# A change to a kernel

A Trainium2 kernel in raw Bass. Each change is traced through the code before it is run; then its result is given, and at the end why.

## The inputs

From the reference program:

~~~python
kernel_name = 'mk_dlrm_tower_d1_rec_r8_7f5029'
~~~

The reference program's inputs, by name, type and shape:

~~~text
dense_ctx: float32 [512, 16]
ids: int32 [512, 39]
tbl_0: float32 [125000, 32]
tbl_1: float32 [1000, 32]
tbl_2: float32 [1250, 32]
tbl_3: float32 [1000, 32]
tbl_4: float32 [1250, 32]
tbl_5: float32 [1250, 32]
tbl_6: float32 [12500, 32]
tbl_7: float32 [1250, 32]
tbl_8: float32 [1250, 32]
tbl_9: float32 [125000, 32]
tbl_10: float32 [1250, 32]
tbl_11: float32 [12500, 32]
tbl_12: float32 [1250, 32]
tbl_13: float32 [12500, 32]
tbl_14: float32 [12500, 32]
tbl_15: float32 [125000, 32]
tbl_16: float32 [1250, 32]
tbl_17: float32 [1000, 32]
tbl_18: float32 [125000, 32]
tbl_19: float32 [125000, 32]
tbl_20: float32 [1250, 32]
tbl_21: float32 [1250, 32]
tbl_22: float32 [12500, 32]
tbl_23: float32 [1250, 32]
tbl_24: float32 [1000, 32]
tbl_25: float32 [12500, 32]
tbl_26: float32 [1000, 32]
tbl_27: float32 [12500, 32]
tbl_28: float32 [1000, 32]
tbl_29: float32 [125000, 32]
tbl_30: float32 [1000, 32]
tbl_31: float32 [12500, 32]
tbl_32: float32 [1250, 32]
tbl_33: float32 [1250, 32]
tbl_34: float32 [1000, 32]
tbl_35: float32 [1250, 32]
tbl_36: float32 [12500, 32]
tbl_37: float32 [12500, 32]
tbl_38: float32 [1000, 32]
W_top1: float32 [757, 512]
b_top1: float32 [512]
W_top2: float32 [512, 256]
b_top2: float32 [256]
W_top3: float32 [256, 1]
L0_rec_w: float32 [32, 741, 32]
~~~

## The kernel

This version passes the check below.

~~~python
import concourse.bass as bass
from concourse import mybir
from contextlib import ExitStack
F = 39
D = 32
B = 512
P = 128
BT = B // P
Q = P // D
NBLK = (F + Q - 1) // Q
ROWS = [125000, 1000, 1250, 1000, 1250, 1250, 12500, 1250, 1250, 125000, 1250, 12500, 1250, 12500, 12500, 125000, 1250,
        1000, 125000, 125000, 1250, 1250, 12500, 1250, 1000, 12500, 1000, 12500, 1000, 125000, 1000, 12500, 1250, 1250,
        1000, 1250, 12500, 12500, 1000]
KH = 125
NHOT = 2
HOT = sorted(range(F), key=lambda f: ROWS[f])[:Q * NHOT]
ORDER = HOT + [f for f in range(F) if f not in HOT]
J = [max(ROWS[ORDER[Q * n + q]] for q in range(Q)) // KH for n in range(NHOT)]
JMAX = max(J)
NPAIR = F * (F - 1) // 2
DENSE = 16
H1, H2 = 512, 256
def pair_index(i, j):
    return i * F - i * (i + 1) // 2 + (j - i - 1)
def plan():
    chunks = []
    for f in range(F):
        n = f // Q
        cross = [(m, [(f, tuple(range(Q)))]) for m in range(n)]
        for m in range(0, n - 1, 2):
            chunks.append((f, cross[m:m + 2]))
        if n % 2:
            if f % 2:
                chunks.append((f, [(n - 1, [(f - 1, tuple(range(Q)))]), cross[n - 1]]))
            elif f == F - 1:
                chunks.append((f, [cross[n - 1], (n, [(Q * n + 1, (0,)), (Q * n + 2, (1,)), (Q * n, (2,))])]))
        if f % Q == Q - 1:
            a = Q * n
            chunks.append((f, [(n, [(a + 1, (0, 2, 3))]), (n, [(a + 2, (0,)), (a, (3,)), (a + 3, (2,))])]))
    return chunks
CHUNKS = plan()
TILES = [t for _, tiles in CHUNKS for t in tiles]
PARTS = [(m, f, qs) for m, parts in TILES for f, qs in parts]
NT, NW = len(TILES), len(PARTS)
FIRST_TILE = [sum(len(t) for _, t in CHUNKS[:k]) for k in range(len(CHUNKS) + 1)]
FIRST_PART = [sum(len(p) for _, t in CHUNKS[:k] for _, p in t) for k in range(len(CHUNKS) + 1)]
PIECE = 16
NPIECE = (NW + PIECE - 1) // PIECE
WC = PIECE * P // Q
ROWS_T = P // Q
KT = (NT + ROWS_T - 1) // ROWS_T
NBATCH = (NT + Q - 1) // Q
TBUF, PRODS, WRING, EHL, NAT = 3, 5, 3, 3, 3
FLUSH = (3, 5)
def z_row(t, q):
    return t // ROWS_T, D * (t % Q) + Q * ((t % ROWS_T) // Q) + q
def batch_of(t):
    return t // Q
def last_chunk_of(batch):
    last = min(Q * batch + Q, NT) - 1
    return next(k for k in range(len(CHUNKS)) if FIRST_TILE[k + 1] > last)
def steps():
    out = [("table", 0), ("weights", 0)]
    for n in range(NHOT):
        stacks = [("feature", Q * (n - 1) + q) for q in range(Q)] if n else []
        if n + 1 < NHOT:
            out += [("table", n + 1), ("weights", n + 1)]
        for j in range(J[n]):
            if stacks and j % 2 == 0:
                out.append(stacks.pop(0))
            out.append(("slice", n, j))
        out += stacks + [("picked", n)]
    out += [("weights", i) for i in range(NHOT, 3)]
    piece = 3
    layer1 = [(done, (use, m)) for use, done in enumerate(FLUSH) for m in range(H1 // P)]
    next_layer1 = 0
    first_use = [next((k for k, c in enumerate(CHUNKS) if any(g == f for _, p in c[1] for g, _ in p)), len(CHUNKS))
                 for f in range(F)]
    need = [min(first_use[f:]) for f in range(F)]
    split, stack = Q * NHOT, Q * (NHOT - 1)
    def stacked():
        nonlocal stack
        out.append(("feature", stack))
        stack += 1
        if stack > Q * NHOT and (stack % Q == 0 or stack == F):
            out.append(("block", (stack - 1) // Q))
    for k in range(len(CHUNKS)):
        while split < F and need[split] <= k + AHEAD_SPLIT:
            if split - stack >= EHL - 1:
                stacked()
            else:
                out.append(("split", split))
                split += 1
        while stack < F and need[stack] <= k + AHEAD_STACK:
            stacked()
        while piece < NPIECE and FIRST_PART[k] >= PIECE * (piece - 3) + 4:
            out.append(("weights", piece))
            piece += 1
        out.append(("chunk", k))
        if layer1 and k >= max(last_chunk_of(layer1[0][0] * ROWS_T // Q - 1) + 5, next_layer1):
            out.append(("layer1", *layer1.pop(0)[1]))
            next_layer1 = k + LAYER1_GAP
    for _, unit in layer1:
        out.append(("layer1", *unit))
    return out
LAYER1_GAP = 3
LEAD = 8
AHEAD_SPLIT, AHEAD_STACK = 5, 2
STEPS = steps()
SPARE = [s for s in STEPS if s[0] in ("feature", "block", "layer1")]
USE = {s: n for n, s in enumerate(SPARE)}
def tower(nc, dense_t, ids_t, tables, hot_ids, hot_rows, pick_c, w_dense, w1_z, w1_dense, b1_t, w2_t, b2_t, w3_t, ident_c, select_c, out):
    fp32 = mybir.dt.float32
    fp32r = mybir.dt.float32r
    bf16 = mybir.dt.bfloat16
    fp16 = mybir.dt.float16
    int32 = mybir.dt.int32
    ALU = mybir.AluOpType
    ACT = mybir.ActivationFunctionType
    w_split = nc.dram_tensor("w_split", (NPIECE, 2, P, WC), fp32, kind="Internal").ap()
    ctx = ExitStack()
    with ctx:
        def sb(name, shape, dt=fp32):
            return ctx.enter_context(nc.sbuf_tensor(name, shape, dt))
        def sem(name):
            return ctx.enter_context(nc.semaphore(name))
        ids = sb("ids_sb", [P, (F - Q * NHOT) * BT], mybir.dt.int32)
        e_nat = sb("e_nat", [P, NAT, BT, Q, D])
        e_parts = sb("e_parts", [P, EHL, BT, 2, 2, D], fp32r)
        e_stack_hot = sb("e_stack_hot", [P, Q * NHOT, B], fp32r)
        e_blk = sb("e_blk", [P, NBLK, B])
        w_raw = sb("w_raw", [P, 2, WC])
        w_parts = sb("w_parts", [P, 2, 2, WC], fp32r)
        w_ring = sb("w_ring", [P, WRING, PIECE, P], fp32r)
        prod = sb("prod", [P, PRODS, 2, B])
        z = sb("z", [P, KT, B])
        w1 = sb("w1", [P, KT, H1])
        w1d = sb("w1d", [DENSE, H1])
        dense = sb("dense", [DENSE, B])
        w2 = sb("w2", [P, H1 // P, H2])
        w3 = sb("w3", [P, H2 // P])
        b1 = sb("b1", [P, H1 // P])
        b2 = sb("b2", [P, H2 // P])
        h1 = sb("h1", [P, H1 // P, B])
        h2 = prod[:, 0]
        y = prod[0:1, 1, 0, :]
        ident = sb("ident", [P, P])
        select = sb("select", [P, 2 * D - Q])
        ident_r = sb("ident_r", [P, P], fp32r)
        with ExitStack() as early:
            def early_sb(name, shape, dt):
                return early.enter_context(nc.sbuf_tensor(name, shape, dt))
            table = early_sb("table", [KH, NHOT, Q, JMAX, D], fp32)
            table_parts = early_sb("table_parts", [KH, 2, 3, Q, JMAX, D], bf16)
            hot_ids_in = early_sb("hot_ids_in", [KH, 2, Q * B], int32)
            hot_ids_16 = early_sb("hot_ids_16", [KH, 2, Q * B], fp16)
            row_of = early_sb("row_of", [KH, NHOT * JMAX], fp32)
            pick_in = early_sb("pick_in", [P, 2, P], fp32)
            pick = early_sb("pick", [P, 2, P], fp32r)
            e_high_t = early_sb("e_high_t", [P, B], fp32r)
            e_low_t = early_sb("e_low_t", [P, B], fp32r)
        e_stack_late = sb("e_stack_late", [P, F - Q * NHOT, B], fp32r)
        onehot = z[0:KH].rearrange("p a b -> p (a b)").bitcast(bf16).rearrange("p (a b) -> p a b", a=KT // 2)
        def e_stack(f):
            return e_stack_hot[:, f, :] if f < Q * NHOT else e_stack_late[:, f - Q * NHOT, :]
        t_ps = [ctx.enter_context(nc.psum_tensor(f"t_ps{i}", [P, 2, B], fp32)) for i in range(TBUF)]
        z_ps = ctx.enter_context(nc.psum_tensor("z_ps", [P, B], fp32))
        spare = ctx.enter_context(nc.psum_tensor("spare", [P, B], fp32))
        h1_ps = [t_ps[m // 2][:, m % 2, :] for m in range(H1 // P)]
        h2_ps = [t_ps[2][:, m, :] for m in range(H2 // P)]
        y_ps = z_ps[0:1, :]
        ids_in = sem("ids_in")
        consts_in = sem("consts_in")
        top_in = sem("top_in")
        table_in = [sem(f"table_in{n}") for n in range(NHOT)]
        hot_ids_arrived = [sem(f"hot_ids_arrived{n}") for n in range(2)]
        pick_ready = sem("pick_ready")
        table_high = sem("table_high")
        table_rest = sem("table_rest")
        table_mid = sem("table_mid")
        table_low = sem("table_low")
        hot_ids_ready = sem("hot_ids_ready")
        onehot_ready = sem("onehot_ready")
        onehot_used = sem("onehot_used")
        picked_out = sem("picked_out")
        hot_high = sem("hot_high")
        hot_low = sem("hot_low")
        gathered = [sem(f"gathered{f}") for f in range(F)]
        pad_zeroed = sem("pad_zeroed")
        e_high = sem("e_high")
        e_low = sem("e_low")
        spare_filled = sem("spare_filled")
        spare_out = sem("spare_out")
        w_raw_in = [sem(f"w_raw_in{i}") for i in range(2)]
        w_high = sem("w_high")
        w_low = sem("w_low")
        w_saved = sem("w_saved")
        w_loaded = [sem(f"w_loaded{i}") for i in range(WRING)]
        t_ready = sem("t_ready")
        prod_ready = sem("prod_ready")
        summed = sem("summed")
        z_out = sem("z_out")
        h1_sum = sem("h1_sum")
        h1_added = sem("h1_added")
        h1_ready = sem("h1_ready")
        h2_sum = sem("h2_sum")
        h2_ready = sem("h2_ready")
        y_sum = sem("y_sum")
        y_ready = sem("y_ready")
        y_stored = sem("y_stored")
        def rows_twice(f):
            rows = e_nat[:, f // Q % NAT, :, f % Q, :]
            return bass.AP(rows.tensor, rows.offset, [rows.ap[0], rows.ap[1], [0, 2], rows.ap[2]])
        block = ctx.enter_context(nc.Block())
        @block.gpsimd
        def _(pool):
            nc.gpsimd.memset(e_blk[P - D:P, NBLK - 1, :], 0.0).then_inc(pad_zeroed, 1)
            pool.wait_ge(ids_in, 16)
            def gather(f):
                if f % Q == 0 and f // Q >= NAT + NHOT:
                    pool.wait_ge(spare_filled, USE["block", f // Q - NAT] + 1)
                for bt in range(BT):
                    at = (f - Q * NHOT) * BT + bt
                    pool.indirect_dma_start(
                        out=e_nat[:, f // Q % NAT, bt, f % Q, :], out_offset=None, in_=tables[ORDER[f]],
                        in_offset=bass.IndirectOffsetOnAxis(ap=ids[:, at:at + 1], axis=0),
                    ).then_inc(gathered[f], 16)
            for f in range(Q * NHOT, Q * NHOT + LEAD):
                gather(f)
            for step in STEPS:
                if step[0] == "split" and step[1] + LEAD < F and step[1] + LEAD >= Q * NHOT + LEAD:
                    gather(step[1] + LEAD)
                elif step[0] == "weights":
                    i = step[1]
                    pool.wait_ge(w_high, i + 1)
                    nc.gpsimd.tensor_tensor(w_parts[:, i % 2, 1, :], w_raw[:, i % 2, :],
                                            w_parts[:, i % 2, 0, :].bitcast(fp32), ALU.subtract).then_inc(w_low, 1)
        @block.sync
        def _(sp):
            def raw(i):
                if i >= 2:
                    sp.wait_ge(w_high, i - 1)
                    sp.wait_ge(w_low, i - 1)
                sp.dma_start(w_raw[:, i % 2, :], w_dense[i]).then_inc(w_raw_in[i % 2], 16)
            def hot(n):
                if n >= 2:
                    sp.wait_ge(hot_ids_ready, n - 1)
                every = hot_ids[n]
                every = bass.AP(every.tensor, every.offset, [[0, KH], [1, Q * B]])
                sp.dma_start(hot_ids_in[:, n % 2, :], every).then_inc(hot_ids_arrived[n % 2], 16)
                for q in range(Q):
                    rows = tables[ORDER[Q * n + q]].rearrange("(p j) x -> p j x", p=KH)
                    sp.dma_start(table[:, n, q, 0:rows.shape[1], :], rows).then_inc(table_in[n], 16)
            sp.dma_start(ids[:], ids_t).then_inc(ids_in, 16)
            hot(0)
            raw(0)
            sp.dma_start(row_of[:], hot_rows).then_inc(consts_in, 16)
            sp.dma_start(pick_in[:], pick_c).then_inc(consts_in, 16)
            sp.dma_start(ident[:], ident_c).then_inc(consts_in, 16)
            sp.dma_start(select[:], select_c).then_inc(consts_in, 16)
            for n in range(1, NHOT):
                hot(n)
            raw(1)
            for i in range(NPIECE):
                sp.wait_ge(w_high, i + 1)
                sp.wait_ge(w_low, i + 1)
                sp.dma_start(w_split[i].rearrange("s p x -> p s x"),
                             w_parts[:, i % 2].bitcast(fp32)).then_inc(w_saved, 16)
                if i + 2 < NPIECE:
                    raw(i + 2)
                sp.wait_ge(w_saved, 16 * (i + 1))
                if i >= WRING:
                    last = PIECE * (i - WRING + 1)
                    sp.wait_ge(t_ready, next(k for k in range(len(CHUNKS)) if FIRST_PART[k + 1] >= last) + 1)
                for s in range(2):
                    piece = w_split[i, s]
                    twice = bass.AP(piece.tensor, piece.offset, [[0, 2], [Q * WC, D], [1, Q * WC]])
                    sp.dma_start(w_ring[2 * D * s:2 * D * (s + 1), i % WRING].bitcast(fp32).rearrange("p a b -> p (a b)"),
                                 twice).then_inc(w_loaded[i % WRING], 16)
                if i == 2:
                    sp.dma_start(w1[:], w1_z).then_inc(top_in, 16)
                    sp.dma_start(w1d[:], w1_dense).then_inc(top_in, 16)
                    sp.dma_start(dense[:], dense_t).then_inc(top_in, 16)
                    sp.dma_start(w2[:], w2_t).then_inc(top_in, 16)
                    sp.dma_start(w3[:], w3_t).then_inc(top_in, 16)
                    sp.dma_start(b1[:], b1_t).then_inc(top_in, 16)
                    sp.dma_start(b2[:], b2_t).then_inc(top_in, 16)
            sp.wait_ge(y_ready, 1)
            sp.dma_start(out.rearrange("b o -> o b"), y).then_inc(y_stored, 16)
            sp.wait_ge(y_stored, 16)
        @block.scalar
        def _(act):
            z_taken = 0
            top_waited = False
            def take_z():
                nonlocal z_taken
                last = min(ROWS_T // Q * (z_taken + 1), NBATCH)
                act.wait_ge(summed, last)
                nc.scalar.copy(z[:, z_taken, :], z_ps[:]).then_inc(z_out, 1)
                z_taken += 1
            for step in STEPS:
                if step[0] == "weights":
                    i = step[1]
                    act.wait_ge(w_raw_in[i % 2], 16 * (i // 2 + 1))
                    if i >= 2:
                        act.wait_ge(w_saved, 16 * (i - 1))
                    nc.scalar.copy(w_parts[:, i % 2, 0, :], w_raw[:, i % 2, :]).then_inc(w_high, 1)
                elif step[0] == "split":
                    f = step[1]
                    act.wait_ge(gathered[f], 16 * BT)
                    if f >= Q * NHOT + EHL:
                        act.wait_ge(spare_filled, USE["feature", f - EHL] + 1)
                    nc.scalar.copy(e_parts[:, f % EHL, :, :, 0, :], rows_twice(f)).then_inc(e_high, 1)
                elif step[0] == "feature":
                    f = step[1]
                    act.wait_ge(spare_filled, USE[step] + 1)
                    nc.scalar.copy(e_stack(f), spare[:]).then_inc(spare_out, 1)
                elif step[0] == "table":
                    n = step[1]
                    act.wait_ge(table_in[n], 16 * Q)
                    if n >= 2:
                        act.wait_ge(onehot_used, sum(J[:n - 1]))
                    part = [table_parts[:, n % 2, i, :, 0:J[n], :] for i in range(3)]
                    nc.scalar.copy(part[0], table[:, n, :, 0:J[n], :]).then_inc(table_high, 1)
                    act.wait_ge(table_rest, n + 1)
                    nc.scalar.copy(part[1], table[:, n, :, 0:J[n], :]).then_inc(table_mid, 1)
                elif step[0] == "picked":
                    n = step[1]
                    act.wait_ge(onehot_used, sum(J[:n + 1]))
                    nc.scalar.copy(e_blk[:, n, :], z_ps[:]).then_inc(picked_out, 1)
                    act.wait_ge(picked_out, n + 1)
                    if n:
                        act.wait_ge(spare_filled, USE["feature", Q * n - 1] + 1)
                    nc.scalar.copy(e_high_t[:], e_blk[:, n, :]).then_inc(hot_high, 1)
                elif step[0] == "block":
                    n = step[1]
                    rows = min(F - Q * n, Q) * D
                    act.wait_ge(spare_filled, USE[step] + 1)
                    nc.scalar.copy(e_blk[0:rows, n, :], spare[0:rows, :]).then_inc(spare_out, 1)
                elif step[0] == "layer1" and step[1] == 0:
                    m = step[2]
                    if not top_waited:
                        act.wait_ge(top_in, 16 * 7)
                        top_waited = True
                    act.wait_ge(spare_filled, USE[step] + 1)
                    nc.scalar.activation(h1[:, m, :], spare[:], ACT.Identity, bias=b1[:, m:m + 1]).then_inc(spare_out, 1)
                elif step[0] == "chunk":
                    if z_taken < KT - 1 and step[1] >= last_chunk_of(ROWS_T // Q * (z_taken + 1) - 1) + 3:
                        take_z()
            while z_taken < KT:
                take_z()
            for m in range(H1 // P):
                act.wait_ge(h1_added, m + 1)
                nc.scalar.activation(h1[:, m, :], h1[:, m, :], ACT.Relu).then_inc(h1_ready, 1)
            for m in range(H2 // P):
                act.wait_ge(h2_sum, m + 1)
                nc.scalar.activation(h2[:, m, :], h2_ps[m], ACT.Relu, bias=b2[:, m:m + 1]).then_inc(h2_ready, 1)
            act.wait_ge(y_sum, 1)
            nc.scalar.copy(y, y_ps).then_inc(y_ready, 1)
        @block.vector
        def _(dve):
            dve.wait_ge(pad_zeroed, 1)
            dve.wait_ge(consts_in, 16 * 4)
            nc.vector.tensor_copy(ident_r[:], ident[:])
            nc.vector.tensor_copy(pick[:], pick_in[:]).then_inc(pick_ready, 1)
            for step in STEPS:
                if step[0] == "table":
                    n = step[1]
                    dve.wait_ge(hot_ids_arrived[n % 2], 16 * (n // 2 + 1))
                    nc.vector.tensor_copy(hot_ids_16[:, n % 2, :], hot_ids_in[:, n % 2, :]).then_inc(hot_ids_ready, 1)
                    part = [table_parts[:, n % 2, i, :, 0:J[n], :] for i in range(3)]
                    rest = table[:, n, :, 0:J[n], :]
                    dve.wait_ge(table_high, n + 1)
                    nc.vector.tensor_tensor(rest, rest, part[0], ALU.subtract).then_inc(table_rest, 1)
                    dve.wait_ge(table_mid, n + 1)
                    nc.vector.tensor_tensor(part[2], rest, part[1], ALU.subtract).then_inc(table_low, 1)
                elif step[0] == "slice":
                    n, j = step[1:]
                    dve.wait_ge(hot_ids_ready, n + 1)
                    at = sum(J[:n]) + j
                    if at >= KT // 2:
                        dve.wait_ge(onehot_used, at - KT // 2 + 1)
                    nc.vector.tensor_scalar(onehot[:, at % (KT // 2), :], hot_ids_16[:, n % 2, :],
                                            row_of[:, n * JMAX + j:n * JMAX + j + 1], None,
                                            ALU.is_equal).then_inc(onehot_ready, 1)
                elif step[0] == "picked":
                    n = step[1]
                    dve.wait_ge(hot_high, n + 1)
                    nc.vector.tensor_tensor(e_low_t[:], e_blk[:, n, :], e_high_t[:].bitcast(fp32),
                                            ALU.subtract).then_inc(hot_low, 1)
                elif step[0] == "split":
                    f = step[1]
                    dve.wait_ge(e_high, f - Q * NHOT + 1)
                    nc.vector.tensor_tensor(e_parts[:, f % EHL, :, :, 1, :], rows_twice(f),
                                            e_parts[:, f % EHL, :, :, 0, :].bitcast(fp32), ALU.subtract).then_inc(e_low, 1)
                elif step[0] == "chunk":
                    k = step[1]
                    tiles = CHUNKS[k][1]
                    first, n = tiles[0][0], len(tiles)
                    by = e_blk[:, first:first + 2, :]
                    if tiles[-1][0] == first:
                        by = e_blk[:, first:first + 1, :].to_broadcast([P, n, B])
                    dve.wait_ge(t_ready, k + 1)
                    if tiles[-1][0] < NHOT:
                        dve.wait_ge(picked_out, tiles[-1][0] + 1)
                    else:
                        dve.wait_ge(spare_out, USE["block", tiles[-1][0]] + 1)
                    if k >= PRODS:
                        dve.wait_ge(summed, batch_of(FIRST_TILE[k - PRODS + 1] - 1) + 1)
                    nc.vector.tensor_tensor(prod[:, k % PRODS, 0:n, :], t_ps[k % TBUF][:, 0:n, :], by,
                                            ALU.mult).then_inc(prod_ready, 1)
                elif step[0] == "layer1" and step[1] == 1:
                    m = step[2]
                    dve.wait_ge(spare_filled, USE[step] + 1)
                    nc.vector.tensor_tensor(h1[:, m, :], spare[:], h1[:, m, :], ALU.add).then_inc(spare_out, 1)
            for m in range(H1 // P):
                dve.wait_ge(h1_sum, m + 1)
                nc.vector.tensor_tensor(h1[:, m, :], h1_ps[m], h1[:, m, :], ALU.add).then_inc(h1_added, 1)
        @block.tensor
        def _(pe):
            batches = 0
            def sums(upto):
                nonlocal batches
                while batches < NBATCH and last_chunk_of(batches) < upto:
                    b = batches
                    pe.wait_ge(prod_ready, last_chunk_of(b) + 1)
                    per = ROWS_T // Q
                    if b == 0:
                        pe.wait_ge(picked_out, NHOT)
                    elif b % per == 0:
                        pe.wait_ge(z_out, b // per)
                    for t in range(Q * b, min(Q * b + Q, NT)):
                        k = next(k for k in range(len(CHUNKS)) if FIRST_TILE[k + 1] > t)
                        g, at = t % Q, Q * (b % per)
                        last = nc.tensor.matmul(z_ps[D * g:D * (g + 1), :], select[:, D - Q - at:2 * D - Q - at],
                                                prod[:, k % PRODS, t - FIRST_TILE[k], :],
                                                start=(b % per == 0), stop=(b % per == per - 1 or t + Q >= NT))
                    last.then_inc(summed, 1)
                    batches += 1
            def spare_free(step):
                if USE[step]:
                    pe.wait_ge(spare_out, USE[step])
            stacks = 0
            pe.wait_ge(pick_ready, 1)
            top_waited = False
            for step in STEPS:
                if step[0] == "slice":
                    n, j = step[1:]
                    pe.wait_ge(table_low, n + 1)
                    if n and j == 0:
                        pe.wait_ge(picked_out, n)
                    at = sum(J[:n]) + j
                    pe.wait_ge(onehot_ready, at + 1)
                    for i in range(3):
                        for q in range(Q):
                            last = nc.tensor.matmul(z_ps[D * q:D * (q + 1), :], table_parts[:, n % 2, i, q, j, :],
                                                    onehot[:, at % (KT // 2), q * B:(q + 1) * B],
                                                    start=(j == 0 and i == 0), stop=(j == J[n] - 1 and i == 2))
                    last.then_inc(onehot_used, 1)
                elif step[0] == "feature" and step[1] < Q * NHOT:
                    f = step[1]
                    pe.wait_ge(hot_low, f // Q + 1)
                    spare_free(step)
                    rows = slice(D * (f % Q), D * (f % Q + 1))
                    nc.tensor.matmul(spare[:], pick[rows, 0, :], e_high_t[rows, :], start=True, stop=False)
                    nc.tensor.matmul(spare[:], pick[rows, 1, :], e_low_t[rows, :], start=False,
                                     stop=True).then_inc(spare_filled, 1)
                elif step[0] == "feature":
                    f = step[1]
                    pe.wait_ge(e_low, f - Q * NHOT + 1)
                    spare_free(step)
                    for bt in range(BT):
                        parts = e_parts[:, f % EHL, bt].rearrange("p r s x -> p (r s x)")
                        last = nc.tensor.matmul(spare[:, bt * P:(bt + 1) * P], parts, ident_r[:], start=True, stop=True)
                    last.then_inc(spare_filled, 1)
                elif step[0] == "block":
                    n = step[1]
                    fs = min(F - Q * n, Q)
                    spare_free(step)
                    for bt in range(BT):
                        last = nc.tensor.transpose(spare[0:fs * D, bt * P:(bt + 1) * P],
                                                   e_nat[:, n % NAT, bt, 0:fs, :].rearrange("p f x -> p (f x)"), ident[:])
                    last.then_inc(spare_filled, 1)
                elif step[0] == "layer1":
                    use, m = step[1:]
                    cols = slice(m * P, (m + 1) * P)
                    if not top_waited:
                        pe.wait_ge(top_in, 16 * 7)
                        top_waited = True
                    spare_free(step)
                    pe.wait_ge(z_out, FLUSH[use])
                    kts = range(FLUSH[use - 1] if use else 0, FLUSH[use])
                    if use == 0:
                        nc.tensor.matmul(spare[:], w1d[:, cols], dense[:], start=True, stop=False)
                    for kt in kts:
                        last = nc.tensor.matmul(spare[:], w1[:, kt, cols], z[:, kt, :],
                                                start=(use > 0 and kt == kts[0]), stop=(kt == kts[-1]))
                    last.then_inc(spare_filled, 1)
                elif step[0] == "chunk":
                    k = step[1]
                    sums(k - TBUF + 1)
                    if k >= TBUF:
                        pe.wait_ge(prod_ready, k - TBUF + 1)
                    part = FIRST_PART[k]
                    for n, (m, parts) in enumerate(CHUNKS[k][1]):
                        for at, (f, qs) in enumerate(parts):
                            i = part // PIECE
                            if part % PIECE == 0:
                                pe.wait_ge(w_loaded[i % WRING], 32 * (i // WRING + 1))
                            if USE["feature", f] + 1 > stacks:
                                stacks = USE["feature", f] + 1
                                pe.wait_ge(spare_out, stacks)
                            last = nc.tensor.matmul(t_ps[k % TBUF][:, n, :], w_ring[:, i % WRING, part % PIECE, :],
                                                    e_stack(f), start=(at == 0), stop=(at == len(parts) - 1))
                            part += 1
                    last.then_inc(t_ready, 1)
            sums(len(CHUNKS))
            pe.wait_ge(z_out, KT)
            for m in range(H1 // P):
                for kt in range(FLUSH[-1], KT):
                    last = nc.tensor.matmul(h1_ps[m], w1[:, kt, m * P:(m + 1) * P], z[:, kt, :],
                                            start=(kt == FLUSH[-1]), stop=(kt == KT - 1))
                last.then_inc(h1_sum, 1)
            for kt in range(H1 // P):
                pe.wait_ge(h1_ready, kt + 1)
                for m in range(H2 // P):
                    last = nc.tensor.matmul(h2_ps[m], w2[:, kt, m * P:(m + 1) * P], h1[:, kt, :],
                                            start=(kt == 0), stop=(kt == H1 // P - 1))
                    if kt == H1 // P - 1:
                        last.then_inc(h2_sum, 1)
            for m in range(H2 // P):
                pe.wait_ge(h2_ready, m + 1)
                last = nc.tensor.matmul(y_ps, w3[:, m:m + 1], h2[:, m, :], start=(m == 0), stop=(m == H2 // P - 1))
            last.then_inc(y_sum, 1)
def lay_out(inputs):
    import numpy as np
    def array(name):
        return np.ascontiguousarray(inputs[name])
    arrays = {f"tbl_{f}": array(f"tbl_{f}") for f in range(F)}
    ids = array("ids")[:, ORDER]
    arrays["hot_ids"] = np.ascontiguousarray(ids.T[:Q * NHOT].reshape(NHOT, Q * B))
    arrays["ids"] = np.ascontiguousarray(ids.reshape(BT, P, F).transpose(1, 2, 0)[:, Q * NHOT:].reshape(P, -1))
    arrays["dense"] = np.ascontiguousarray(array("dense_ctx").T)
    w = array("L0_rec_w")
    parts = np.zeros((D, NPIECE * PIECE, Q, D), w.dtype)
    for n, (m, f, qs) in enumerate(PARTS):
        for q in qs:
            a, b = ORDER[f], ORDER[Q * m + q]
            parts[:, n, q, :] = w[:, pair_index(b, a), :] if b < a else w[:, pair_index(a, b), :].T
    arrays["w"] = np.ascontiguousarray(parts.reshape(D, NPIECE, Q * WC).transpose(1, 0, 2).reshape(NPIECE, P, WC))
    w1 = array("W_top1")
    w1_z = np.zeros((P, KT, H1), w1.dtype)
    for t, (m, parts_) in enumerate(TILES):
        kt = z_row(t, 0)[0]
        for f, qs in parts_:
            for q in qs:
                a, b = ORDER[f], ORDER[Q * m + q]
                w1_z[z_row(t, q)[1], kt] = w1[pair_index(min(a, b), max(a, b))]
    arrays["w1_z"] = w1_z
    arrays["w1_dense"] = np.ascontiguousarray(w1[NPAIR:])
    arrays["b1"] = np.ascontiguousarray(array("b_top1").reshape(H1 // P, P).T)
    arrays["w2"] = np.ascontiguousarray(array("W_top2").reshape(H1 // P, P, H2).transpose(1, 0, 2))
    arrays["b2"] = np.ascontiguousarray(array("b_top2").reshape(H2 // P, P).T)
    arrays["w3"] = np.ascontiguousarray(array("W_top3").reshape(H2 // P, P).T)
    arrays["ident"] = np.eye(P, dtype=np.float32)
    select = np.zeros((P, 2 * D - Q), np.float32)
    for q in range(Q):
        select[D * q:D * (q + 1), D - Q + q] = 1.0
    arrays["select"] = select
    row_of = np.zeros((KH, NHOT, JMAX), np.float32)
    for n in range(NHOT):
        row_of[:, n, :J[n]] = np.arange(KH * J[n]).reshape(KH, J[n])
    arrays["hot_rows"] = row_of.reshape(KH, NHOT * JMAX)
    pick = np.zeros((Q, D, 2, 2, 2, D), np.float32)
    for s in range(2):
        for x in range(D):
            pick[:, x, s, :, s, x] = 1.0
    arrays["pick"] = pick.reshape(P, 2, P)
    return arrays
def kernel(**inputs):
    import concourse.bacc as _bacc
    from concourse import mybir as _mybir
    from concourse.bass_utils import run_bass_kernel_spmd as _run
    nc = _bacc.Bacc("TRN2", target_bir_lowering=False, num_devices=1)
    arrays = {f"in_{name}": a for name, a in lay_out(inputs).items()}
    aps = {name: nc.dram_tensor(name, a.shape, _mybir.dt.from_np(a.dtype), kind="ExternalInput").ap()
           for name, a in arrays.items()}
    out = nc.dram_tensor("out_y", (B, 1), _mybir.dt.float32, kind="ExternalOutput").ap()
    tower(nc, aps["in_dense"], aps["in_ids"], [aps[f"in_tbl_{f}"] for f in range(F)],
          aps["in_hot_ids"], aps["in_hot_rows"], aps["in_pick"], aps["in_w"], aps["in_w1_z"],
          aps["in_w1_dense"], aps["in_b1"], aps["in_w2"], aps["in_b2"], aps["in_w3"], aps["in_ident"],
          aps["in_select"], out)
    r = _run(nc, [arrays], core_ids=[0])
    return r.results[0]["out_y"]
~~~

## The check

Each version is built for the chip and then run in the instruction-level simulator with its race detector on. The run must end, and the outputs must be finite and agree with the reference within bounds. A version can fail by a data race, a semaphore race, a deadlock, NaN or inf, wrong values, a read of memory that it has not written, or a refusal by the build. The simulator fills memory that was never written with NaN and refuses most reads of bytes that still belong to an earlier tile. The race detector takes semaphore waits and drains, with what follows from them, as order. Queue order serves between TensorE's matmuls and transposes, except in the row-tile case below; on another engine it does not order a compute instruction's write after an earlier compute instruction's read, whatever the distance. It also counts as data races, when nothing orders them, two engines on one PSUM bank and 32-partition quadrant, reads included; two matmuls from different row tiles of one tiling mode into one bank and quadrant; and two Pool instructions in which different Q7 cores both read or both write the same 16 partitions, the cores being counted from each operand's start partition. A wait on an engine's compute instruction covers its earlier compute instructions. Most reads of SBUF or PSUM bytes last written under another tensor's name are refused, padding included.

## Change 1, to the kernel above

~~~diff
--- before.py
+++ after.py
@@ -50,7 +50,8 @@
 ROWS_T = P // Q
 KT = (NT + ROWS_T - 1) // ROWS_T
 NBATCH = (NT + Q - 1) // Q
-TBUF, PRODS, WRING, EHL, NAT = 3, 5, 3, 3, 3
+TBUF, WRING, EHL, NAT = 3, 3, 3, 3
+PRODS = 7
 FLUSH = (3, 5)
 def z_row(t, q):
     return t // ROWS_T, D * (t % Q) + Q * ((t % ROWS_T) // Q) + q
@@ -61,6 +62,7 @@
     return next(k for k in range(len(CHUNKS)) if FIRST_TILE[k + 1] > last)
 def steps():
     out = [("table", 0), ("weights", 0)]
+    piece = NHOT
     for n in range(NHOT):
         stacks = [("feature", Q * (n - 1) + q) for q in range(Q)] if n else []
         if n + 1 < NHOT:
@@ -69,9 +71,11 @@
             if stacks and j % 2 == 0:
                 out.append(stacks.pop(0))
             out.append(("slice", n, j))
+            if piece < NPIECE and (n or j >= W_FROM):
+                out.append(("weights", piece))
+                piece += 1
         out += stacks + [("picked", n)]
-    out += [("weights", i) for i in range(NHOT, 3)]
-    piece = 3
+    out += [("weights", i) for i in range(piece, NPIECE)]
     layer1 = [(done, (use, m)) for use, done in enumerate(FLUSH) for m in range(H1 // P)]
     next_layer1 = 0
     first_use = [next((k for k, c in enumerate(CHUNKS) if any(g == f for _, p in c[1] for g, _ in p)), len(CHUNKS))
@@ -93,9 +97,6 @@
                 split += 1
         while stack < F and need[stack] <= k + AHEAD_STACK:
             stacked()
-        while piece < NPIECE and FIRST_PART[k] >= PIECE * (piece - 3) + 4:
-            out.append(("weights", piece))
-            piece += 1
         out.append(("chunk", k))
         if layer1 and k >= max(last_chunk_of(layer1[0][0] * ROWS_T // Q - 1) + 5, next_layer1):
             out.append(("layer1", *layer1.pop(0)[1]))
@@ -104,8 +105,10 @@
         out.append(("layer1", *unit))
     return out
 LAYER1_GAP = 3
-LEAD = 8
-AHEAD_SPLIT, AHEAD_STACK = 5, 2
+W_FROM = 2
+WBUF = 4
+AHEAD_SPLIT = 5
+AHEAD_STACK = 2
 STEPS = steps()
 SPARE = [s for s in STEPS if s[0] in ("feature", "block", "layer1")]
 USE = {s: n for n, s in enumerate(SPARE)}
@@ -129,8 +132,6 @@
         e_parts = sb("e_parts", [P, EHL, BT, 2, 2, D], fp32r)
         e_stack_hot = sb("e_stack_hot", [P, Q * NHOT, B], fp32r)
         e_blk = sb("e_blk", [P, NBLK, B])
-        w_raw = sb("w_raw", [P, 2, WC])
-        w_parts = sb("w_parts", [P, 2, 2, WC], fp32r)
         w_ring = sb("w_ring", [P, WRING, PIECE, P], fp32r)
         prod = sb("prod", [P, PRODS, 2, B])
         z = sb("z", [P, KT, B])
@@ -150,9 +151,10 @@
         with ExitStack() as early:
             def early_sb(name, shape, dt):
                 return early.enter_context(nc.sbuf_tensor(name, shape, dt))
+            w_raw = early_sb("w_raw", [P, WBUF, WC], fp32)
+            w_parts = early_sb("w_parts", [P, WBUF, 2, WC], fp32r)
             table = early_sb("table", [KH, NHOT, Q, JMAX, D], fp32)
             table_parts = early_sb("table_parts", [KH, 2, 3, Q, JMAX, D], bf16)
-            hot_ids_in = early_sb("hot_ids_in", [KH, 2, Q * B], int32)
             hot_ids_16 = early_sb("hot_ids_16", [KH, 2, Q * B], fp16)
             row_of = early_sb("row_of", [KH, NHOT * JMAX], fp32)
             pick_in = early_sb("pick_in", [P, 2, P], fp32)
@@ -160,6 +162,7 @@
             e_high_t = early_sb("e_high_t", [P, B], fp32r)
             e_low_t = early_sb("e_low_t", [P, B], fp32r)
         e_stack_late = sb("e_stack_late", [P, F - Q * NHOT, B], fp32r)
+        hot_ids_in = [a[0:KH, 0:Q, :].rearrange("p a b -> p (a b)").bitcast(int32) for a in (h1, w1)]
         onehot = z[0:KH].rearrange("p a b -> p (a b)").bitcast(bf16).rearrange("p (a b) -> p a b", a=KT // 2)
         def e_stack(f):
             return e_stack_hot[:, f, :] if f < Q * NHOT else e_stack_late[:, f - Q * NHOT, :]
@@ -191,10 +194,10 @@
         e_low = sem("e_low")
         spare_filled = sem("spare_filled")
         spare_out = sem("spare_out")
-        w_raw_in = [sem(f"w_raw_in{i}") for i in range(2)]
+        w_raw_in = [sem(f"w_raw_in{i}") for i in range(WBUF)]
         w_high = sem("w_high")
         w_low = sem("w_low")
-        w_saved = sem("w_saved")
+        w_saved = [sem(f"w_saved{i}") for i in range(WBUF)]
         w_loaded = [sem(f"w_loaded{i}") for i in range(WRING)]
         t_ready = sem("t_ready")
         prod_ready = sem("prod_ready")
@@ -225,29 +228,28 @@
                         out=e_nat[:, f // Q % NAT, bt, f % Q, :], out_offset=None, in_=tables[ORDER[f]],
                         in_offset=bass.IndirectOffsetOnAxis(ap=ids[:, at:at + 1], axis=0),
                     ).then_inc(gathered[f], 16)
-            for f in range(Q * NHOT, Q * NHOT + LEAD):
+            for f in range(Q * NHOT, F):
                 gather(f)
-            for step in STEPS:
-                if step[0] == "split" and step[1] + LEAD < F and step[1] + LEAD >= Q * NHOT + LEAD:
-                    gather(step[1] + LEAD)
-                elif step[0] == "weights":
-                    i = step[1]
-                    pool.wait_ge(w_high, i + 1)
-                    nc.gpsimd.tensor_tensor(w_parts[:, i % 2, 1, :], w_raw[:, i % 2, :],
-                                            w_parts[:, i % 2, 0, :].bitcast(fp32), ALU.subtract).then_inc(w_low, 1)
         @block.sync
         def _(sp):
             def raw(i):
-                if i >= 2:
-                    sp.wait_ge(w_high, i - 1)
-                    sp.wait_ge(w_low, i - 1)
-                sp.dma_start(w_raw[:, i % 2, :], w_dense[i]).then_inc(w_raw_in[i % 2], 16)
+                sp.dma_start(w_raw[:, i % WBUF, :], w_dense[i]).then_inc(w_raw_in[i % WBUF], 16)
+            def load(i):
+                sp.wait_ge(w_saved[i % WBUF], 16 * (i // WBUF + 1))
+                if i >= WRING:
+                    last = PIECE * (i - WRING + 1)
+                    sp.wait_ge(t_ready, next(k for k in range(len(CHUNKS)) if FIRST_PART[k + 1] >= last) + 1)
+                for s in range(2):
+                    piece = w_split[i, s]
+                    twice = bass.AP(piece.tensor, piece.offset, [[0, 2], [Q * WC, D], [1, Q * WC]])
+                    sp.dma_start(w_ring[2 * D * s:2 * D * (s + 1), i % WRING].bitcast(fp32).rearrange("p a b -> p (a b)"),
+                                 twice).then_inc(w_loaded[i % WRING], 16)
             def hot(n):
                 if n >= 2:
                     sp.wait_ge(hot_ids_ready, n - 1)
                 every = hot_ids[n]
                 every = bass.AP(every.tensor, every.offset, [[0, KH], [1, Q * B]])
-                sp.dma_start(hot_ids_in[:, n % 2, :], every).then_inc(hot_ids_arrived[n % 2], 16)
+                sp.dma_start(hot_ids_in[n % 2], every).then_inc(hot_ids_arrived[n % 2], 16)
                 for q in range(Q):
                     rows = tables[ORDER[Q * n + q]].rearrange("(p j) x -> p j x", p=KH)
                     sp.dma_start(table[:, n, q, 0:rows.shape[1], :], rows).then_inc(table_in[n], 16)
@@ -260,31 +262,23 @@
             sp.dma_start(select[:], select_c).then_inc(consts_in, 16)
             for n in range(1, NHOT):
                 hot(n)
-            raw(1)
+            for i in range(1, WBUF):
+                raw(i)
             for i in range(NPIECE):
                 sp.wait_ge(w_high, i + 1)
                 sp.wait_ge(w_low, i + 1)
                 sp.dma_start(w_split[i].rearrange("s p x -> p s x"),
-                             w_parts[:, i % 2].bitcast(fp32)).then_inc(w_saved, 16)
-                if i + 2 < NPIECE:
-                    raw(i + 2)
-                sp.wait_ge(w_saved, 16 * (i + 1))
-                if i >= WRING:
-                    last = PIECE * (i - WRING + 1)
-                    sp.wait_ge(t_ready, next(k for k in range(len(CHUNKS)) if FIRST_PART[k + 1] >= last) + 1)
-                for s in range(2):
-                    piece = w_split[i, s]
-                    twice = bass.AP(piece.tensor, piece.offset, [[0, 2], [Q * WC, D], [1, Q * WC]])
-                    sp.dma_start(w_ring[2 * D * s:2 * D * (s + 1), i % WRING].bitcast(fp32).rearrange("p a b -> p (a b)"),
-                                 twice).then_inc(w_loaded[i % WRING], 16)
-                if i == 2:
-                    sp.dma_start(w1[:], w1_z).then_inc(top_in, 16)
-                    sp.dma_start(w1d[:], w1_dense).then_inc(top_in, 16)
-                    sp.dma_start(dense[:], dense_t).then_inc(top_in, 16)
-                    sp.dma_start(w2[:], w2_t).then_inc(top_in, 16)
-                    sp.dma_start(w3[:], w3_t).then_inc(top_in, 16)
-                    sp.dma_start(b1[:], b1_t).then_inc(top_in, 16)
-                    sp.dma_start(b2[:], b2_t).then_inc(top_in, 16)
+                             w_parts[:, i % WBUF].bitcast(fp32)).then_inc(w_saved[i % WBUF], 16)
+                if i + WBUF < NPIECE:
+                    raw(i + WBUF)
+                if 1 <= i <= WRING:
+                    load(i - 1)
+            sp.wait_ge(hot_ids_ready, NHOT)
+            for tile, source in ((w1, w1_z), (w1d, w1_dense), (dense, dense_t), (w2, w2_t), (w3, w3_t), (b1, b1_t),
+                                 (b2, b2_t)):
+                sp.dma_start(tile[:], source).then_inc(top_in, 16)
+            for i in range(WRING, NPIECE):
+                load(i)
             sp.wait_ge(y_ready, 1)
             sp.dma_start(out.rearrange("b o -> o b"), y).then_inc(y_stored, 16)
             sp.wait_ge(y_stored, 16)
@@ -301,10 +295,10 @@
             for step in STEPS:
                 if step[0] == "weights":
                     i = step[1]
-                    act.wait_ge(w_raw_in[i % 2], 16 * (i // 2 + 1))
-                    if i >= 2:
-                        act.wait_ge(w_saved, 16 * (i - 1))
-                    nc.scalar.copy(w_parts[:, i % 2, 0, :], w_raw[:, i % 2, :]).then_inc(w_high, 1)
+                    act.wait_ge(w_raw_in[i % WBUF], 16 * (i // WBUF + 1))
+                    if i >= WBUF:
+                        act.wait_ge(w_saved[i % WBUF], 16 * (i // WBUF))
+                    nc.scalar.copy(w_parts[:, i % WBUF, 0, :], w_raw[:, i % WBUF, :]).then_inc(w_high, 1)
                 elif step[0] == "split":
                     f = step[1]
                     act.wait_ge(gathered[f], 16 * BT)
@@ -313,6 +307,9 @@
                     nc.scalar.copy(e_parts[:, f % EHL, :, :, 0, :], rows_twice(f)).then_inc(e_high, 1)
                 elif step[0] == "feature":
                     f = step[1]
+                    if f == Q * NHOT:
+                        for i in range(WBUF):
+                            act.wait_ge(w_saved[i], 16 * len(range(i, NPIECE, WBUF)))
                     act.wait_ge(spare_filled, USE[step] + 1)
                     nc.scalar.copy(e_stack(f), spare[:]).then_inc(spare_out, 1)
                 elif step[0] == "table":
@@ -367,7 +364,7 @@
                 if step[0] == "table":
                     n = step[1]
                     dve.wait_ge(hot_ids_arrived[n % 2], 16 * (n // 2 + 1))
-                    nc.vector.tensor_copy(hot_ids_16[:, n % 2, :], hot_ids_in[:, n % 2, :]).then_inc(hot_ids_ready, 1)
+                    nc.vector.tensor_copy(hot_ids_16[:, n % 2, :], hot_ids_in[n % 2]).then_inc(hot_ids_ready, 1)
                     part = [table_parts[:, n % 2, i, :, 0:J[n], :] for i in range(3)]
                     rest = table[:, n, :, 0:J[n], :]
                     dve.wait_ge(table_high, n + 1)
@@ -388,6 +385,11 @@
                     dve.wait_ge(hot_high, n + 1)
                     nc.vector.tensor_tensor(e_low_t[:], e_blk[:, n, :], e_high_t[:].bitcast(fp32),
                                             ALU.subtract).then_inc(hot_low, 1)
+                elif step[0] == "weights":
+                    i = step[1]
+                    dve.wait_ge(w_high, i + 1)
+                    nc.vector.tensor_tensor(w_parts[:, i % WBUF, 1, :], w_raw[:, i % WBUF, :],
+                                            w_parts[:, i % WBUF, 0, :].bitcast(fp32), ALU.subtract).then_inc(w_low, 1)
                 elif step[0] == "split":
                     f = step[1]
                     dve.wait_ge(e_high, f - Q * NHOT + 1)
~~~

### Trace

1. The hunks in order.
- `PRODS` goes 5 to 7: ring `prod` and its `summed` wait.
- `steps()` emits "weights" beside the slices instead of among the chunks. `LEAD` goes; `W_FROM` and `WBUF` come.
- `w_raw` and `w_parts` get 4 slots and move into the `early` stack, which shares bytes with `e_stack_late`.
- `hot_ids_in` becomes two int32 views, of `h1` and `w1`.
- `w_raw_in` and `w_saved` become lists of 4.
- Pool issues all gathers in a row and loses the low-half subtract, which goes to DVE.
- SP gains `load(i)`, a new loop order, and the top weights after `hot_ids_ready`.
- ACT uses modulo `WBUF` and waits for all `w_saved` at feature 8.

2. Constants. Cross tiles number 4*(0+...+8)+3*9 = 171. Nine full groups give 18 more and the last group 1, so NT = 190, KT = 6, and there are 95 chunks. NW = 171+36+3 = 210 and NPIECE = 14. `ROWS` has nine entries of 1000, so all eight hot features have 1000 rows and J = [8, 8].

3. Steps order. Weights 0 and 1 come with the tables. For n=0, j=2..7 emit pieces 2..7; for n=1, j=0..5 emit 8..13. `range(piece, NPIECE)` is then empty. `W_FROM` is bound before `STEPS = steps()`. Each piece is emitted once, in order, which the counts of `w_high` and `w_low` need.

4. Space in bytes per partition.
- ids 496, e_nat 6144, e_parts 6144, e_stack_hot 16384, e_blk 20480, w_ring 24576: 74224.
- prod 7*4096 = 28672, z 12288, w1 12288, w1d 2048, dense 2048: 131568.
- w2 4096, w3+b1+b2 32, h1 8192, ident 512, select 240, ident_r 512: 145152.
- Early: w_raw 8192, w_parts 16384, table 8192, table_parts 12288, hot_ids_16 8192, row_of 64, pick_in and pick 2048, e_high_t and e_low_t 4096: 59456. `e_stack_late` is 31*2048 = 63488, the larger.

The total is 208640. The Trainium skill's SBUF page gives 224 KiB less 16 KiB of scratch, about 208 KiB, so about 4,200 remain. The old layout (prod 8192 smaller, w buffers 12288 outside) totals 212736, so the new one is smaller. It fits.

5. Split buffers, slot 0. `raw(0)` fills it. ACT waits `w_raw_in[0]` 16 and copies (`w_high` 1). DVE waits `w_high` 1 and subtracts (`w_low` 1). SP waits both, saves (`w_saved[0]` 16), then issues `raw(4)`. ACT for i=4 waits `w_raw_in[0]` 32 and `w_saved[0]` 16 before writing `w_parts` slot 0. DVE's low write waits `w_high` 5, so it follows the save too. `raw(4)` follows both readers of `w_raw`. Last trip i=13, slot 1: `w_raw_in[1]` 64, and `w_saved[1]` 48 from saves 1, 5 and 9. Closed.

6. Can a wait on `w_saved` be met by the wrong increments? Save 8 is issued only after `w_high` 9, before which ACT waited `w_saved[0]` >= 32. So no two saves of one slot are in flight. `load(3)`, after the loop, waits `w_saved[3]` >= 16; save 3 had fully landed before save 7 was issued. `w_raw_in` follows the same pattern. This meets the DMA page's demand for one semaphore per in-flight slot.

7. Does the DVE instruction fit? Both inputs and the output start at partition 0 in SBUF, with an fp32 bitcast of the fp32r half, the same form as the "split" subtract. Its neighbours (table, slice, picked) touch other bytes, and its cross-engine input is behind `w_high`.

8. Is `e_stack_late` written while early bytes are still in use? Its first writer is feature 8, since `stacked()` starts at 4 and goes up. ACT there waits `w_saved[i]` to 16*len(range(i, 14, 4)): 64, 64, 48, 48. Every save follows `w_high` and `w_low`, so the ACT and DVE reads of `w_raw` and the DMA reads of `w_parts` are covered.

The other early tensors go through `spare_filled` of feature 8. PE has by then passed every slice (`table_low`, `onehot_ready`), the hot picks (`hot_low`) and `pick_ready`. ACT's reads of `table` reach PE through `table_mid` and DVE's `table_low`. Later late features follow on ACT behind the same waits. Each feature is written under `e_stack_late` before PE's `spare_out` wait lets it read. Closed.

9. `hot_ids_in` views. `h1[0:125, 0:4, :]` is 2048 fp32, matching Q*B = 2048; `w1` has 6 rows and takes 4, contiguous. The DMA writes and DVE reads under the same tensor names. `w1` is overwritten after `sp.wait_ge(hot_ids_ready, NHOT)`, which DVE raises on completing both copies. `h1` is first overwritten by ACT in layer1 use 0, behind a `spare_filled` that PE raised after `onehot_ready`, later in DVE's queue than the read; a wait on an engine's compute instruction covers its earlier compute ones. All 7 top loads still make `top_in` 112.

10. Can SP block? In the first loop it waits only on the split counts and, for `load(0..2)`, on `w_saved`; no `t_ready`. ACT at feature 8 therefore gets its saves, since all weights steps precede it. The feedback through the slices: ACT piece 7 needs save 3, which needs DVE piece 3, behind slice (0,3), which needs `onehot_used` 1 from PE slice (0,0), which needs only table 0. Each wait points to an earlier step. `load(3)` waits for the chunk that ends part 15, which needs pieces 0 and perhaps 1, loaded. `load(13)` waits on parts up to 175, inside pieces 0..10. No cycle.

11. `w_ring` reuse: `load(i)` waits `t_ready` past piece i-3, and PE had waited `w_loaded` for it, so neither bytes nor counts collide. `w_split` is read after its save's full count.

12. Gathers. Blocks 2, 3 and 4 fill slots 2, 0 and 1 with no wait, all fresh. f=20 returns to slot 2 and waits for block 2's fill; PE's block step follows features 8..11, each behind `e_low`, so ACT, DVE and PE reads are finished. f=36 waits for block 6. Split 20 comes after at least 18 features are stacked, so block 2 precedes it and Pool cannot hang. Pool now queues 48 indirect DMAs before its first wait, against 32; the Trainium skill warns that too many Pool descriptors can hang but gives no count that this must exceed.

13. `PRODS` = 7. DVE at k=7 waits `summed` for `batch_of(FIRST_TILE[1]-1)+1` = 1, the batch of tiles 0..3 (chunks 0, 1). PE runs that batch before chunk 4, since `sums(k-2)` needs 1 < 2. At k=94 the slot's last user is chunk 87, batch 43, summed before PE's chunk 90. PE reads use `k % PRODS` too. `h2` and `y` in slots 0 and 1 are written after `h2_sum`, past every sum. Closed.

14. The riskiest new access is ACT writing `e_stack_late` over `w_parts`; `act.wait_ge(w_saved[i], 16 * len(range(i, NPIECE, WBUF)))` closes it. No fault was found in ordering, counts, space or names; the residual doubt is the longer Pool queue and unseen builder details. The forecast is that the version passes.

Verdict before the run: it passes the check (chance of passing: 88 in 100).

### Result

The version passed the check.

## Why change 1 passed

A near version failed with a semaphore race:

~~~text
SemaphoreRace: SP (I-461) waits for semaphore $168 w_saved >= 16, which can be met by SP (I-454) (incremented it to 16) and also by SP (I-458) (incremented it to 32): on hardware the wait may pass after either.
~~~

From that version to this one:

~~~diff
--- before.py
+++ after.py
@@ -198,5 +198,5 @@
         w_high = sem("w_high")
         w_low = sem("w_low")
-        w_saved = sem("w_saved")
+        w_saved = [sem(f"w_saved{i}") for i in range(WBUF)]
         w_loaded = [sem(f"w_loaded{i}") for i in range(WRING)]
         t_ready = sem("t_ready")
@@ -236,5 +236,5 @@
                 sp.dma_start(w_raw[:, i % WBUF, :], w_dense[i]).then_inc(w_raw_in[i % WBUF], 16)
             def load(i):
-                sp.wait_ge(w_saved, 16 * (i + 1))
+                sp.wait_ge(w_saved[i % WBUF], 16 * (i // WBUF + 1))
                 if i >= WRING:
                     last = PIECE * (i - WRING + 1)
@@ -269,5 +269,5 @@
                 sp.wait_ge(w_low, i + 1)
                 sp.dma_start(w_split[i].rearrange("s p x -> p s x"),
-                             w_parts[:, i % WBUF].bitcast(fp32)).then_inc(w_saved, 16)
+                             w_parts[:, i % WBUF].bitcast(fp32)).then_inc(w_saved[i % WBUF], 16)
                 if i + WBUF < NPIECE:
                     raw(i + WBUF)
@@ -298,5 +298,5 @@
                     act.wait_ge(w_raw_in[i % WBUF], 16 * (i // WBUF + 1))
                     if i >= WBUF:
-                        act.wait_ge(w_saved, 16 * (i - WBUF + 1))
+                        act.wait_ge(w_saved[i % WBUF], 16 * (i // WBUF))
                     nc.scalar.copy(w_parts[:, i % WBUF, 0, :], w_raw[:, i % WBUF, :]).then_inc(w_high, 1)
                 elif step[0] == "split":
@@ -309,5 +309,6 @@
                     f = step[1]
                     if f == Q * NHOT:
-                        act.wait_ge(w_saved, 16 * NPIECE)
+                        for i in range(WBUF):
+                            act.wait_ge(w_saved[i], 16 * len(range(i, NPIECE, WBUF)))
                     act.wait_ge(spare_filled, USE[step] + 1)
                     nc.scalar.copy(e_stack(f), spare[:]).then_inc(spare_out, 1)
~~~

The weak place is the count of the `w_split` saves. SP now issues save 1 before `load(0)` waits for save 0, so two saves are in flight.

The near version gave all saves one `w_saved`. Its wait `16 * (i + 1)` is 16 for `load(0)`, and the message names that wait, `w_saved >= 16`, with I-454 and I-458 as both able to meet it; these are likely saves 0 and 1. The rule comes from the message: a wait must not be meetable by an increment that it does not count and that is ordered neither after the wait nor after the increments that it counts. The Trainium skill's DMA page agrees for the chip: engines of a later DMA can fill an earlier one's count, so each in-flight slot needs its own semaphore.

Here `w_saved[i % WBUF]` separates the four slots. Within one slot, `act.wait_ge(w_saved[i % WBUF], 16 * (i // WBUF))` comes before the copy that raises `w_high`, and SP waits for `w_high` before the slot's next save. So save 4 cannot be in flight with save 0. Feature 8's four waits, 64, 64, 48 and 48, cover all 14 saves before `e_stack_late` overwrites `w_parts`.

The kernel before the change kept one `w_saved` safely, because `sp.wait_ge(w_saved, 16 * (i + 1))` followed every save before the next was issued.

The trace in hindsight. Step 6 decided it: no two saves of one slot are in flight, which is the property the near version lacked across its saves. Step 8 correctly covers the overlay. Step 12 is false in "before its first wait": `pool.wait_ge(ids_in, 16)` precedes every gather, and the 48 gathers (32 before) lie between it and the next wait. Step 10 is false in "needs only table 0": PE slice (0,0) also waits for `pick_ready` and for `onehot_ready` 1, which DVE raises only after its table 1 and weights 0 and 1 steps; these are all earlier steps, so its "No cycle" stands. The other counts recompute: 190 tiles, 95 chunks, 14 pieces, 208640 bytes. The pass settles space, build and the longer Pool queue for the simulator only; the descriptor load of 48 gathers on a chip is not run. No step rested on left-out lines.

To carry over. When a change lets a second DMA be issued before a wait that counts only the first, check that the two do not increment one semaphore, unless the second's increment is ordered after the first's; with a semaphore per slot, check that reuse of the slot waits for its previous full count.
